# A change to a kernel

A Trainium2 kernel in raw Bass. Each change is traced through the code before it is run; then its result is given, and at the end why.

## The inputs

From the reference program:

~~~python
kernel_name = 'mk_pixart_seq_d2_seqx_r8_73e909'
~~~

The reference program's inputs, by name, type and shape:

~~~text
x: float32 [2, 512, 128]
ctx_1024: float32 [2, 77, 128]
cond_1024: float32 [2, 128]
L0_xcond_ln1_g: float32 [128]
L0_xcond_ln1_b: float32 [128]
L0_xcond_aff1_w: float32 [128, 256]
L0_xcond_aff1_b: float32 [256]
L0_xcond_ln2_g: float32 [128]
L0_xcond_ln2_b: float32 [128]
L0_xcond_aff2_w: float32 [128, 256]
L0_xcond_aff2_b: float32 [256]
L0_xcond_sa_qw: float32 [128, 128]
L0_xcond_sa_qb: float32 [128]
L0_xcond_sa_kw: float32 [128, 128]
L0_xcond_sa_kb: float32 [128]
L0_xcond_sa_vw: float32 [128, 128]
L0_xcond_sa_vb: float32 [128]
L0_xcond_sa_ow: float32 [128, 128]
L0_xcond_sa_ob: float32 [128]
L0_xcond_ca_qw: float32 [128, 128]
L0_xcond_ca_qb: float32 [128]
L0_xcond_ca_kw: float32 [128, 128]
L0_xcond_ca_kb: float32 [128]
L0_xcond_ca_vw: float32 [128, 128]
L0_xcond_ca_vb: float32 [128]
L0_xcond_ca_ow: float32 [128, 128]
L0_xcond_ca_ob: float32 [128]
L0_xcond_ffn_w1: float32 [128, 512]
L0_xcond_ffn_b1: float32 [512]
L0_xcond_ffn_w2: float32 [512, 128]
L0_xcond_ffn_b2: float32 [128]
L1_xcond_ln_gamma: float32 [128]
L1_xcond_ln_beta: float32 [128]
L1_xcond_Wq: float32 [128, 128]
L1_xcond_Wk: float32 [128, 128]
L1_xcond_Wv: float32 [128, 128]
L1_xcond_router_W: float32 [384, 3]
L1_xcond_router_b: float32 [3]
L1_xcond_e_w1: float32 [3, 384, 256]
L1_xcond_e_b1: float32 [3, 256]
L1_xcond_e_w2: float32 [3, 256, 128]
L1_xcond_e_b2: float32 [3, 128]
L1_xcond_gate_w1: float32 [384, 128]
L1_xcond_gate_b1: float32 [128]
L1_xcond_gate_w2: float32 [128, 128]
L1_xcond_gate_b2: float32 [128]
L1_xcond_out_w: float32 [128, 128]
L1_xcond_out_b: float32 [128]
~~~

## The kernel

This version passes the check below. Parts that the changes do not touch are left out, as marked.

~~~python
from contextlib import ExitStack
import concourse.bass as bass
from concourse import mybir
F32 = mybir.dt.float32
BF16 = mybir.dt.bfloat16
ALU = mybir.AluOpType
ACT = mybir.ActivationFunctionType
AX = mybir.AxisListType
B, L, D = 2, 512, 128
H, DH = 16, 8
LC = 77
DFF = 512
P = 128
QT = L // P
E, RH = 3, 256
RC = RH // P
NE = E * RC + 1
NF = DFF // P
EPS = 1e-5
SCALE = 1.0 / (DH ** 0.5)
SCALE1 = D ** -0.5
HEADS = 4
GROUPS = H // HEADS
PARTS = 3
Q_RUNS = [(0, 0, 3), (3, 1, 2), (5, 2, 1)]
K_RUNS = [(5, None, 1), (3, None, 2), (0, None, 3)]
STACK_DMAS = 16 * 3
STRIP_DMAS = 16 * 2
STACK = 6 * DH
STRIP = 64
VECTORS = [("ln1_g", 1), ("ln1_b", 1), ("aff1_b", 2), ("ln2_g", 1), ("ln2_b", 1), ("aff2_b", 2),
           ("sa_qb", 1), ("sa_kb", 1), ("sa_vb", 1), ("sa_ob", 1), ("ca_qb", 1), ("ca_kb", 1),
           ("ca_vb", 1), ("ca_ob", 1), ("ffn_b1", DFF // P), ("ffn_b2", 1), ("ln_gamma", 1),
           ("ln_beta", 1), ("e_b1", E * RC), ("gate_b1", 1), ("gate_b2", 1), ("out_b", 1),
           ("cond", B)]
EARLY = [("vec", sum(n for _, n in VECTORS)), ("aff1_w", 2 * D), ("sa_qw", D), ("sa_kw", D),
         ("sa_vw", D)]
LATE = [("ctxT", B * LC), ("ca_kw", D), ("ca_vw", D), ("Wk", D), ("WqT", D), ("Wv", D),
# ... lines 39 to 41 left out
def places(fields):
    at, out = 0, {}
    for name, n in fields:
        out[name] = at
        at += n
    return out, at
VEC_AT, _ = places(VECTORS)
EARLY_AT, EARLY_N = places(EARLY)
LATE_AT, LATE_N = places(LATE)
SELF, CROSS = 0, 1
TWO_ONES = 1 + 0x3F80 / 2 ** 23
EVENTS = (4 * QT, 4)
OPENING = 6
LEAD = 8
BLOCKS = [(kind, k) for k in range(H // 4) for kind in ("q", "k")]
BUILT = H // 4
FIRST = 4
K_SLOTS = (0, 1, 2, 0, 1, 0)
Q_SLOTS = (0, 0, 0, 1, 1, 2)
NORM_OPEN = 3
ROUND = (0, "M", 1, 2, "M", "V", "M", 3, "M")
WITH_V = ROUND.index("V")
RING = GROUPS
HIDDEN_RING = (3, 6)
def plan():
    steps = []
    units = [(kind, b, g) for kind in (SELF, CROSS) for b in range(B) for g in range(GROUPS)]
    rounds = [(u, kt) for u in units for kt in range(QT if u[0] == SELF else 1)]
# ... lines 70 to 78 left out
    def put(n, place, step):
        due.setdefault((n, place), []).append(step)
# ... lines 81 to 109 left out
    for n, step in ((3, "small_ln"), (4, "small_hidden"), (5, "small_router")):
        put(n, len(ROUND) - 1, (step,))
    put(7, 0, ("strips_x",))
    for n, (unit, kt) in enumerate(rounds):
        kind, b, g = unit
        at = units.index(unit)
        last = kt == (QT if kind == SELF else 1) - 1
# ... lines 117 to 176 left out
    steps += [("hidden_ev", 0, 0), ("router", 0), ("hidden_ev", 0, 1)]
    steps += hidden(0, 2, 3)
    steps += [("norm_back", 0, 1), ("router_probs", 0)]
    steps += hidden(0, 3, NE)
    steps += [("ffn1", 1, c) for c in range(NF)] + [("spread", 0)]
    steps += [("ffn2", 1, c) for c in range(NF)] + [("combine", 0, 0), ("norm", 1, 1)]
    steps += [("combine", 0, c) for c in range(1, 5)] + [("norm_back", 1, 1)]
    steps += [("combine", 0, c) for c in range(5, E * RC)] + [("context", 1), ("routed", 0), ("out", 0)]
    steps += [("hidden_x", 1, c) for c in range(3)] + [("context_probs", 1)]
    steps += [("hidden_x", 1, 3), ("context_value", 1), ("hidden_x", 1, 4), ("hidden_x", 1, 5)]
    steps += [("hidden_ev", 1, 0), ("router", 1)] + [("hidden_ev", 1, c) for c in range(1, 4)]
    steps += [("router_probs", 1), ("hidden_ev", 1, 4), ("hidden_ev", 1, 5), ("hidden_x", 1, 6)]
    steps += [("spread", 1), ("hidden_ev", 1, 6)]
    steps += [("combine", 1, c) for c in range(E * RC)] + [("routed", 1), ("out", 1)]
    return steps
def hidden(b, first, end):
    return [(half, b, c) for c in range(first, end) for half in ("hidden_x", "hidden_ev")]
def counts(steps):
    seen, out = {}, []
    for s in steps:
        k = s[0]
        out.append(seen.get(k, 0))
        seen[k] = out[-1] + 1
    return out
def block_program(nc, x_nat, x_T, early, late, router_b, e_b2, out_T):
    steps = plan()
    nth = counts(steps)
    TURNS = {"mrows": "mT_out", "natural": "o_out", "turn": "oT_out", "project": "x_out",
             "queries": "rest_qx", "ctx_k": "kxf_out", "ctx_v": "v1_out", "small_ln": "ln_copied",
             "small_hidden": "hidden_copied", "small_router": "router_copied"}
    bank_reader, before = [], ("v_out", 2)
    for st, n in zip(steps, nth):
        bank_reader.append(before)
# ... lines 210 to 218 left out
    ROUNDS = sum(s[0] == "scores" for s in steps) // HEADS
# ... lines 220 to 223 left out
    with ExitStack() as ctx:
        def sb(name, shape, dt=F32):
            return ctx.enter_context(nc.sbuf_tensor(name, shape, dt))
        def psum(name, shape, dt=F32):
            return ctx.enter_context(nc.psum_tensor(name, shape, dt))
        def sem(name):
            return ctx.enter_context(nc.semaphore(name))
        xn = sb("xn", [P, B * QT, D])
        xT = sb("xT", [P, B, L])
        w_early = sb("w_early", [P, EARLY_N])
        w_late = sb("w_late", [P, LATE_N])
        rb_row = sb("rb_row", [1, E])
        b2_rows = sb("b2_rows", [E, D])
        ident = sb("ident", [P, P])
        ident16 = sb("ident16", [P, P], BF16)
        ones_row = sb("ones_row", [1, P])
        pick = sb("pick", [E, E, P])
        half = sb("half", [P, B * QT])
        stats = sb("stats", [P, B * QT, 6])
        mv = sb("mv", [P, B * QT, 2])
# ... lines 244 to 247 left out
        normed = sb("normed", [P, B * QT, D])
        xnT = sb("xnT", [P, B, L])
        QS = sb("QS", [P, B, H // 2, L], BF16)
        KS = sb("KS", [P, B, H // 2, L], BF16)
        QX = sb("QX", [P, B, H // 2, L], BF16)
        KX = sb("KX", [P, H // 2, B * LC], BF16)
# ... lines 254 to 263 left out
        VS = sb("VS", [P, B * QT, H, 32])
        VX = sb("VX", [LC, B, H, 32])
        PT = sb("PT", [P, 2, HEADS, L])
# ... lines 267 to 270 left out
        U = sb("U", [P, 2, L])
        rden = sb("rden", [P, 2, QT, 8])
        O = sb("O", [P, QT, D])
        OT = sb("OT", [P, L])
# ... lines 275 to 278 left out
        hbias = sb("hbias", [P, E * RC + 1, B])
# ... lines 280 to 286 left out
        evT = sb("evT", [P, B, L])
        lg = sb("lg", [P, B, QT, E])
        rmx = sb("rmx", [P, B, QT])
        rsum = sb("rsum", [P, B, QT])
        rrec = sb("rrec", [P, B, QT])
        prT = sb("prT", [E, B, L])
        ehf = [w[:, :, :, :].rearrange("p b k t -> p (b k t)").bitcast(F32) for w in (QS, KS)]
        rtT = PT[:, 0, 0:2, :]
        gT = PT[:, 0, 2:4, :]
        dT = PT[:, 1, 0:2, :]
        S = psum("S", [P, 3, 512])
        ST = psum("ST", [P, 3, 512])
        UP = psum("UP", [P, 512])
        MB = psum("MB", [P, 512])
        MB16 = MB[:, :].bitcast(BF16)
        def bank(b, i):
            n = 4 * b + i
            if n < 4:
                return ST[:, n, :] if n < 3 else S[:, 2, :]
            return [S[:, 0, :], S[:, 1, :], UP[:, :], MB[:, :]][n - 4]
        def block_bank(n):
            if n < FIRST:
                return [ST[:, 2, :], S[:, 2, :], ST[:, 0, :], MB[:, :]][n]
            return [ST[:, 1, :], ST[:, 2, :], ST[:, 0, :]][(n - FIRST) % 3]
        def mlp_bank(b, c):
            return S[:, c % 2, :] if b == 0 else bank(b, c)
        def mlp_out_bank(b):
            return S[:, 0, :] if b == 0 else bank(b, 3)
        def eh(b, c):
            return ehf[b][:, c * L:(c + 1) * L]
        def norm_bank(site, b, i):
            return S[:, i, :] if (site, b) == (1, 0) else bank(b, i)
        def hidden_bank(b, c):
            if b == 0:
                return bank(0, c % HIDDEN_RING[0])
            return [bank(1, 0), bank(1, 1), bank(0, 2), bank(0, 3), bank(0, 0), bank(0, 1)][c % HIDDEN_RING[1]]
        def spread_bank(b, e):
            return bank(0, e) if b == 0 else [bank(1, 2), bank(1, 1), bank(0, 2)][e]
        scr_q = nc.dram_tensor("scr_q", [2 * B, 6, P, L], BF16, kind="Internal").ap()
        scr_k = nc.dram_tensor("scr_k", [B, 6, P, L], BF16, kind="Internal").ap()
        scr_kx = nc.dram_tensor("scr_kx", [6, P, B * LC], BF16, kind="Internal").ap()
        def ve(name, i=0, n=1):
            at = EARLY_AT["vec"] + VEC_AT[name] + i
            return w_early[:, at:at + n]
        def we(name, i=0, n=D):
            at = EARLY_AT[name] + i * D
            return w_early[:, at:at + n]
        def wl(name, i=0, n=D):
            at = LATE_AT[name] + i * D
            return w_late[:, at:at + n]
        names = """ld_x0 ld_x1 ld_early ld_xT ld_late ld_small ident16_set ident_set consts ones_set zeros_set
# ... lines 338 to 347 left out
            proj_ready x_out qx_ready qx1_out rest_qx qx2_out qx3_out
            n_ready n_stats n_aggr n_var n_rstd n_normed nT_ready nT_out0 nT_out1
            f_ready f_out f2_ready x3_out l_s_ready l_max l_sub l_exp l_sum l_rec l_p l_pT l_pT_out
            l_ev l_ev_out r_ready r_lg r_mx r_sub r_exp r_sum r_rec r_p r_pT r_pT_out
            e_ready e_out pb_ready e_scaled e2_ready rt_out g2_ready g_out d_ready d_out y_out
            stored""".split()
        s = {n: sem(n) for n in names}
        block = ctx.enter_context(nc.Block())
        def stack(eng, scr, dense, runs, done, parts):
            for at, first, times in runs:
                name, n = parts[times - 1 if first is None else first]
                eng.wait_ge(s[name], n)
                if first is None:
                    src = dense[:, 0:times, :]
                else:
                    src = dense[:, first:first + 1, :].to_broadcast([P, times, dense.shape[2]])
                eng.dma_start(scr[at:at + times].rearrange("i p t -> p i t"), src).then_inc(done, 16)
        def strips(eng, dst, scr, done, k0=0):
            for q in range(2):
                src = scr[:, 64 * q:64 * q + 64, :].rearrange("i (d k) t -> i d k t", d=DH)
                eng.dma_start(dst[STRIP * q:STRIP * q + STACK, k0:, :].rearrange("p k t -> p (k t)"),
                              src[:, :, k0:, :].rearrange("i d k t -> i d (k t)")).then_inc(done, 16)
        @block.sync
        def _(sp):
            sp.dma_start(xn[:, 0:QT, :], x_nat[:, 0:QT, :]).then_inc(s["ld_x0"], 16)
            sp.dma_start(w_early[:, :], early).then_inc(s["ld_early"], 16)
            sp.dma_start(xn[:, QT:B * QT, :], x_nat[:, QT:B * QT, :]).then_inc(s["ld_x1"], 16)
            sp.dma_start(w_late[:, :], late).then_inc(s["ld_late"], 16)
            sp.dma_start(xT[:, :, :], x_T).then_inc(s["ld_xT"], 16)
            sp.dma_start(rb_row[:, :], router_b).then_inc(s["ld_small"], 16)
            sp.dma_start(b2_rows[:, :], e_b2).then_inc(s["ld_small"], 16)
            for i, step in enumerate(steps):
                if step[0] == "mrows":
                    kind, b, g = step[1:]
                    n = nth[i]
                    sp.wait_ge(s["mT_out"], n + 1)
                    dst = QS if kind == SELF else QX
                    for q in range(2):
                        row = STRIP * q + STACK
                        sp.dma_start(dst[row:row + PARTS, b, 2 * g:2 * g + 2, :],
                                     mT[2 * PARTS * q:2 * PARTS * (q + 1), n % 2, :]
                                     ).then_inc(s[f"mrows_in{n % 2}"], 16)
                elif step[0] == "queries":
                    b = step[1]
                    stack(sp, scr_q[B + b], part[:, 0, :, :], Q_RUNS, s[f"stack_qx{b}"],
                          [(x, b + 1) for x in ("qx1_out", "qx2_out", "qx3_out")])
                    sp.wait_ge(s[f"stack_qx{b}"], STACK_DMAS)
                    strips(sp, QX[:, b, :, :], scr_q[B + b], s[f"strips_qx{b}"])
                elif step[0] == "stack1":
                    stack(sp, scr_q[1], part1[:, 0, :, :], Q_RUNS, s["stack_q1"], [("split1", x) for x in (1, 3, 4)])
                    stack(sp, scr_k[1], part1[:, 1, :, :], K_RUNS, s["stack_k1"], [("split1", x) for x in (5, 7, 8)])
                elif step[0] == "strips1":
                    sp.wait_ge(s["ones_set"], 3)
                    sp.wait_ge(s["stack_q1"], STACK_DMAS)
                    strips(sp, QS[:, 1, :, :], scr_q[1], s["strips_1"])
                    sp.wait_ge(s["stack_k1"], STACK_DMAS)
                    strips(sp, KS[:, 1, :, :], scr_k[1], s["strips_1"])
                elif step[0] == "stack_x":
                    stack(sp, scr_kx, partx[:, :, :], K_RUNS, s["stack_kx"], [("split_x", x) for x in (1, 3, 4)])
                elif step[0] == "strips_x":
                    sp.wait_ge(s["stack_kx"], STACK_DMAS)
                    strips(sp, KX[:, :, :], scr_kx, s["strips_kx"])
            for b in range(B):
                sp.wait_ge(s["y_out"], b + 1)
                sp.dma_start(out_T[b], dT[:, b, :]).then_inc(s["stored"], 16)
            sp.wait_ge(s["stored"], 16 * B)
        @block.gpsimd
        def _(pool):
            g = nc.gpsimd
            def select_ones(t, n, sem, pattern):
                pool.wait_ge(s["zeros_set"], n)
                g.affine_select(out=t, in_=t, compare_op=ALU.not_equal, fill=1.0, base=0, pattern=pattern,
                                channel_multiplier=1).then_inc(sem, 1)
            g.memset(ident16[:, :], 0.0).then_inc(s["zeros_set"], 1)
            select_ones(ident16[:, :], 1, s["ident16_set"], [[-1, P]])
            g.memset(selk[:, :, :, :].bitcast(F32), 0.0).then_inc(s["selk_zero"], 1)
# ... lines 424 to 438 left out
                v = t[:, :, :, :].rearrange("p a (r s j) c -> p (a r) s j c", s=2, j=HEADS)
                for sl in range(2):
                    g.memset(v[:, :, sl, :, 16 * sl + DH], 1.0).then_inc(s["ones_set"], 1)
            g.memset(pick[:, :, :], 0.0).then_inc(s["zeros_set"], 1)
            g.memset(ones_row[:, :], 1.0).then_inc(s["consts"], 1)
            select_ones(pick[:, :, :], 4, s["consts"], [[-1, E], [0, P]])
            def parts_of(full, dense, sem, n):
                g.tensor_copy(dense[:, 0, :], full).then_inc(sem, 1)
                pool.wait_ge(sem, n + 1)
                g.tensor_tensor(full, full, dense[:, 0, :], ALU.subtract).then_inc(sem, 1)
                pool.wait_ge(sem, n + 2)
                g.tensor_copy(dense[:, 1, :], full).then_inc(sem, 1)
                pool.wait_ge(sem, n + 3)
                g.tensor_tensor(dense[:, 2, :], full, dense[:, 1, :], ALU.subtract).then_inc(sem, 1)
# ... lines 453 to 498 left out
                        g.tensor_tensor(hbias[:, 0:NE - 1, b], hp[:, 0:NE - 1, b], ve("e_b1", 0, NE - 1), ALU.add)
                        g.tensor_tensor(hbias[:, NE - 1:NE, b], hp[:, NE - 1:NE, b], ve("gate_b1"), ALU.add)
# ... lines 501 to 508 left out
        def _(pe):
# ... lines 510 to 520 left out
            def turn_in(b, dst):
                for t in range(QT):
                    pe.wait_ge(s["normed_out"], b * QT + t + 1)
                    last = nc.tensor.transpose(dst[:, t * P:(t + 1) * P], normed[:, b * QT + t, :], ident[:, :])
                last.then_inc(s["normT_ready"], 1)
            def project_v(b, dst):
                for t in range(QT):
                    last = mm(dst[:, t * P:(t + 1) * P], xnT[:, b, t * P:(t + 1) * P], we("sa_vw"), start=True, stop=True)
                last.then_inc(s["v_ready"], 1)
# ... lines 530 to 533 left out
            def block_part(n, p):
                kind, k = BLOCKS[n]
                sel, j = (selq, 0) if kind == "q" else (selk, 1)
                return mm(block_bank(n), sel[:, p, k, :], part[:, j, p, :], start=(p == 0), stop=(p == PARTS - 1))
# ... lines 538 to 578 left out
            def scores(unit, kt, n, j):
                kind, b, g = unit
                if n == 0:
                    pe.wait_ge(s["block_act"], len(BLOCKS) - 1)
                m = mrows_nth[unit]
                pe.wait_ge(s[f"mrows_in{m % 2}"], 32 * (m // 2 + 1))
                k = HEADS * n + j
                if k >= 3:
                    pe.wait_ge(s["exp_out"], k - 2)
                r = slice(STRIP * (j % 2), STRIP * (j % 2) + STACK + PARTS)
                block = 2 * g + j // 2
                if kind == SELF:
                    mm(ST[:, k % 3, :], KS[r, b, block, kt * P:(kt + 1) * P], QS[r, b, block, :],
                       start=True, stop=True).then_inc(s["st_ready"], 1)
                else:
                    mm(ST[0:LC, k % 3, :], KX[r, block, b * LC:(b + 1) * LC], QX[r, b, block, :],
                       start=True, stop=True).then_inc(s["st_ready"], 1)
# ... lines 596 to 618 left out
            for i, step in enumerate(steps):
# ... lines 620 to 662 left out
                elif kind == "small_ln":
# ... lines 664 to 669 left out
                    mm(MB[:, at:at + 1], wl("sa_ow"), ve("sa_vb"), start=True, stop=True)
                    mm(MB[:, at + 1:at + 2], wl("ca_ow"), ve("ca_vb"), start=True, stop=True).then_inc(s["ln_ready"], 1)
                elif kind == "small_hidden":
                    for c in range(E * RC + 1):
                        last = mm(MB[:, B * c:B * c + B], e_w1(wl, c, 2), cond, start=True, stop=True)
                    last.then_inc(s["hidden_ready"], 1)
                elif kind == "small_router":
                    pe.wait_ge(s["consts"], 2)
                    pe.wait_ge(s["ld_small"], 32)
                    for b in range(B):
                        o = MB[:, E * b:E * b + E]
                        mm(o, cond[:, b:b + 1].to_broadcast([P, P]), router_w(w_late, 2), start=True, stop=False)
                        last = mm(o, ones_row[:, :], rb_row[:, :], start=False, stop=True)
                    last.then_inc(s["router_ready"], 1)
                elif kind == "scores":
                    scores(*step[1:])
                elif kind == "values":
                    values(*step[1:])
# ... lines 688 to 765 left out
                elif kind == "router":
                    b = step[1]
                    pe.wait_ge(s["l_ev_out"], b + 1)
                    for t in range(QT):
                        o = bank(b, 3)[:, t * E:(t + 1) * E]
                        mm(o, xnT[:, b, t * P:(t + 1) * P], router_w(w_late, 0), start=True, stop=False)
                        last = mm(o, evT[:, b, t * P:(t + 1) * P], router_w(w_late, 1), start=False, stop=True)
                    last.then_inc(s["r_ready"], 1)
                elif kind == "hidden_x":
                    b, c = step[1:]
                    if c >= HIDDEN_RING[b]:
                        pe.wait_ge(s["e_out"], b * NE + c - HIDDEN_RING[b] + 1)
                    elif b == 1 and c == 3:
                        pe.wait_ge(s["rt_out"], 1)
                    elif b == 1 and c == 4:
                        pe.wait_ge(s["g_out"], 1)
                    elif b == 1 and c == 5:
                        pe.wait_ge(s["d_out"], 1)
                    mm(hidden_bank(b, c), e_w1(wl, c, 0), xnT[:, b, :], start=True, stop=False)
                elif kind == "hidden_ev":
                    b, c = step[1:]
                    pe.wait_ge(s["l_ev_out"], b + 1)
                    mm(hidden_bank(b, c), e_w1(wl, c, 1), evT[:, b, :], start=False, stop=True).then_inc(s["e_ready"], 1)
                elif kind == "router_probs":
                    b = step[1]
                    pe.wait_ge(s["r_p"], b + 1)
                    for t in range(QT):
                        last = nc.tensor.transpose(bank(b, 3)[0:E, t * P:(t + 1) * P], lg[:, b, t, :], ident[:, :])
                    last.then_inc(s["r_pT"], 1)
                elif kind == "spread":
                    b = step[1]
                    pe.wait_ge(s["e_out"], NE if b == 0 else NE + E)
                    pe.wait_ge(s["r_pT_out"], b + 1)
                    for e in range(E):
                        mm(spread_bank(b, e), pick[:, e, :], prT[:, b, :], start=True, stop=True).then_inc(s["pb_ready"], 1)
                    mm(bank(b, 3), b2_rows[:, :], prT[:, b, :], start=True, stop=False)
                elif kind == "combine":
                    b, c = step[1:]
                    pe.wait_ge(s["e_scaled"], b * E * RC + c + 1)
                    last = mm(bank(b, 3), wl("e_w2", c), eh(b, c), start=False, stop=(c == E * RC - 1))
                    if c == E * RC - 1:
                        last.then_inc(s["e2_ready"], 1)
                elif kind == "out":
                    b = step[1]
                    pe.wait_ge(s["e_out"], (b + 1) * NE)
                    mm(bank(b, 0), wl("gate_w2"), eh(b, E * RC), start=True, stop=True).then_inc(s["g2_ready"], 1)
                    pe.wait_ge(s["rt_out"], b + 1)
                    mm(bank(b, 1), wl("out_w"), rtT[:, b, :], start=True, stop=True).then_inc(s["d_ready"], 1)
        @block.scalar
        def _(act):
            a = nc.scalar.activation
            def first_part(ps, bias, dense, out_sem):
                a(dense, ps, ACT.Identity, bias=bias).then_inc(out_sem, 1)
            act.wait_ge(s["ident16_set"], 1)
            act.wait_ge(s["selk_zero"], 1)
            for slot, p in enumerate(K_SLOTS):
                nc.scalar.copy(slot_of(selk, p, slot), dense_columns(ident16)).then_inc(s["selk_set"], 1)
            act.wait_ge(s["ld_early"], 16)
            act.wait_ge(s["aff_out"], 1)
# ... lines 825 to 852 left out
            for i, step in enumerate(steps):
# ... lines 854 to 940 left out
                elif kind == "context_value":
                    b = step[1]
                    act.wait_ge(s["l_ev"], b + 1)
                    nc.scalar.copy(evT[:, b, :], bank(b, 2)).then_inc(s["l_ev_out"], 1)
                elif kind == "router":
                    b = step[1]
                    act.wait_ge(s["r_sub"], b + 1)
                    a(lg[:, b, :, :], lg[:, b, :, :], ACT.Exp).then_inc(s["r_exp"], 1)
                elif kind == "hidden_ev":
                    b, c = step[1:]
                    act.wait_ge(s["e_ready"], nth[i] + 1)
                    a(eh(b, c), hidden_bank(b, c), ACT.Silu, bias=hbias[:, c, b:b + 1]).then_inc(s["e_out"], 1)
                elif kind == "out":
                    b = step[1]
                    act.wait_ge(s["g2_ready"], b + 1)
                    a(gT[:, b, :], bank(b, 0), ACT.Sigmoid, bias=ve("gate_b2")).then_inc(s["g_out"], 1)
        @block.vector
        def _(dve):
            v = nc.vector
# ... lines 960 to 976 left out
            def normalise_in(b):
                dve.wait_ge(s["rstd_out"], b + 1)
                for t in range(b * QT, (b + 1) * QT):
                    v.tensor_scalar(normed[:, t, :], xn[:, t, :], mv[:, t, 0:1], rstd[:, t:t + 1],
                                    ALU.subtract, ALU.mult).then_inc(s["normed_out"], 1)
# ... lines 982 to 1002 left out
            for i, step in enumerate(steps):
# ... lines 1004 to 1044 left out
                elif kind == "norm":
# ... lines 1046 to 1055 left out
                    dve.wait_ge(s["n_aggr"], n + 1)
                    v.tensor_scalar(rstd[:, b * QT:(b + 1) * QT], mv[:, b * QT:(b + 1) * QT, 1], EPS, None, ALU.add).then_inc(s["n_var"], 1)
                elif kind == "norm_back":
                    site, b = step[1:]
                    dve.wait_ge(s["n_rstd"], norm_nth[site, b] + 1)
                    for t in range(QT):
                        k = b * QT + t
                        last = v.tensor_scalar(normed[:, k, :], norm_bank(site, b, 0)[:, t * P:(t + 1) * P], mv[:, k, 0:1],
                                               rstd[:, k:k + 1], ALU.subtract, ALU.mult)
                    last.then_inc(s["n_normed"], 1)
                elif kind == "ffn2" and step[2] == NF - 1:
                    b = step[1]
                    dve.wait_ge(s["f2_ready"], b + 1)
                    v.scalar_tensor_tensor(xT[:, b, :], mlp_out_bank(b), ve("ffn_b2"), xT[:, b, :], ALU.add, ALU.add).then_inc(s["x3_out"], 1)
                elif kind == "context":
                    b = step[1]
# ... lines 1072 to 1090 left out
                    v.tensor_reduce(rmx[:, b, :], lg[:, b, :, :], AX.X, ALU.max).then_inc(s["r_mx"], 1)
                    dve.wait_ge(s["r_mx"], b + 1)
                    v.tensor_tensor(lg[:, b, :, :], lg[:, b, :, :], rmx[:, b, :].unsqueeze(2).to_broadcast([P, QT, E]), ALU.subtract).then_inc(s["r_sub"], 1)
                elif kind == "router_probs":
                    b = step[1]
                    dve.wait_ge(s["r_exp"], b + 1)
                    v.tensor_reduce(rsum[:, b, :], lg[:, b, :, :], AX.X, ALU.add).then_inc(s["r_sum"], 1)
                    dve.wait_ge(s["r_sum"], b + 1)
                    v.reciprocal(rrec[:, b, :], rsum[:, b, :]).then_inc(s["r_rec"], 1)
                    dve.wait_ge(s["r_rec"], b + 1)
                    v.tensor_tensor(lg[:, b, :, :], lg[:, b, :, :], rrec[:, b, :].unsqueeze(2).to_broadcast([P, QT, E]), ALU.mult).then_inc(s["r_p"], 1)
                    dve.wait_ge(s["r_pT"], b + 1)
                    v.tensor_copy(prT[:, b, :], bank(b, 3)[0:E, :]).then_inc(s["r_pT_out"], 1)
                elif kind == "spread":
                    b = step[1]
                    for e in range(E):
                        dve.wait_ge(s["pb_ready"], b * E + e + 1)
                        for c in range(RC):
                            k = e * RC + c
                            dve.wait_ge(s["e_out"], b * NE + k + 1)
                            v.tensor_tensor(eh(b, k), eh(b, k), spread_bank(b, e), ALU.mult).then_inc(s["e_scaled"], 1)
                elif kind == "routed":
                    b = step[1]
                    dve.wait_ge(s["e2_ready"], b + 1)
                    v.tensor_copy(rtT[:, b, :], bank(b, 3)).then_inc(s["rt_out"], 1)
                elif kind == "out":
                    b = step[1]
                    dve.wait_ge(s["d_ready"], b + 1)
                    dve.wait_ge(s["g_out"], b + 1)
                    v.scalar_tensor_tensor(dT[:, b, :], bank(b, 1), ve("out_b"), gT[:, b, :], ALU.add, ALU.mult).then_inc(s["d_out"], 1)
                    dve.wait_ge(s["d_out"], b + 1)
                    v.tensor_tensor(dT[:, b, :], dT[:, b, :], xT[:, b, :], ALU.add).then_inc(s["y_out"], 1)
def e_w1(wl, c, part):
    if c == E * RC:
        return wl("gate_w1", part)
    return wl("e_w1", (part * E + c // RC) * RC + c % RC)
def router_w(w_late, part):
    at = LATE_AT["router_W"] + part * E
    return w_late[:, at:at + E]
def slot_of(sel, p, slot):
    return sel[:, p, :, :].rearrange("p k (q c) -> p k q c", q=2)[:, :, :, slot * DH:(slot + 1) * DH]
def dense_columns(ident16):
    return ident16[:, :].rearrange("p (q d k) -> p k q d", q=2, d=DH)
def last_round(steps, gather):
    _, kind, b, r = gather
    return max(s[3] for s in steps if s[0] == "values" and s[1] == (kind, b, 2 * r + 1))
def modulation(dve, v, s, aff, lnA, lnB, ps, ve, site, bias, g, bb, out_sem):
    for i in range(2):
        last = v.tensor_scalar(aff[:, site, i, :], ps[:, B * i:B * i + B], ve(bias, i), None, ALU.add)
# ... lines 1140 to 1145 left out
def kernel(**inputs):
# ... lines 1147 to 1155 left out
    for k in ("sa", "ca"):
        a[k + "_vw"], a[k + "_vb"], a[k + "_ow"] = a[k + "_vw"][:, order], a[k + "_vb"][order], a[k + "_ow"][order]
    def wide(w):
        n = w.shape[0] // P
        return w.reshape(n, P, -1).transpose(1, 0, 2).reshape(P, -1)
    vec = np.concatenate([(a["cond_1024"] if n == "cond" else a[n]).reshape(k, P).T for n, k in VECTORS], axis=1)
    late = dict(a, ctxT=a["ctx_1024"].reshape(B * LC, D).T, WqT=a["Wq"].T, ffn_w2=wide(a["ffn_w2"]),
                router_W=wide(a["router_W"]), gate_w1=wide(a["gate_w1"]),
                e_w1=a["e_w1"].reshape(E, 3, P, RH).transpose(2, 1, 0, 3).reshape(P, -1),
                e_w2=wide(a["e_w2"].reshape(E * RH, D)))
    feeds = {
        "x_nat": a["x"].reshape(B * QT, P, D).transpose(1, 0, 2),
        "x_T": a["x"].transpose(2, 0, 1),
        "early": np.concatenate([vec if n == "vec" else a[n] for n, _ in EARLY], axis=1),
        "late": np.concatenate([late[n] for n, _ in LATE], axis=1),
        "router_b": a["router_b"].reshape(1, E),
        "e_b2": a["e_b2"],
    }
    feeds = {k: np.ascontiguousarray(v) for k, v in feeds.items()}
    nc = bacc.Bacc("TRN2", target_bir_lowering=False, num_devices=1)
    args = [nc.dram_tensor(k, v.shape, mybir.dt.from_np(v.dtype), kind="ExternalInput").ap() for k, v in feeds.items()]
    out = nc.dram_tensor("out_T", (B, D, L), F32, kind="ExternalOutput").ap()
    block_program(nc, *args, out)
    got = run(nc, [feeds], core_ids=[0]).results[0]["out_T"]
    return np.ascontiguousarray(got.transpose(0, 2, 1))
~~~

## The check

Each version is built for the chip and then run in the instruction-level simulator with its race detector on. The run must end, and the outputs must be finite and agree with the reference within bounds. A version can fail by a data race, a semaphore race, a deadlock, NaN or inf, wrong values, a read of memory that it has not written, or a refusal by the build. The simulator fills memory that was never written with NaN and refuses most reads of bytes that still belong to an earlier tile.

## Change 1, to the kernel above

~~~diff
--- before.py
+++ after.py
@@ -31,7 +31,7 @@
 VECTORS = [("ln1_g", 1), ("ln1_b", 1), ("aff1_b", 2), ("ln2_g", 1), ("ln2_b", 1), ("aff2_b", 2),
            ("sa_qb", 1), ("sa_kb", 1), ("sa_vb", 1), ("sa_ob", 1), ("ca_qb", 1), ("ca_kb", 1),
            ("ca_vb", 1), ("ca_ob", 1), ("ffn_b1", DFF // P), ("ffn_b2", 1), ("ln_gamma", 1),
-           ("ln_beta", 1), ("e_b1", E * RC), ("gate_b1", 1), ("gate_b2", 1), ("out_b", 1),
+           ("ln_beta", 1), ("e_b1", E * RC), ("gate_b1", 1), ("e_b2", E),
            ("cond", B)]
 EARLY = [("vec", sum(n for _, n in VECTORS)), ("aff1_w", 2 * D), ("sa_qw", D), ("sa_kw", D),
          ("sa_vw", D)]
@@ -63,6 +63,7 @@
 WITH_V = ROUND.index("V")
 RING = GROUPS
 HIDDEN_RING = (3, 6)
+CHUNKS = (NE - 1,) + tuple(range(NE - 1))
 def plan():
     steps = []
     units = [(kind, b, g) for kind in (SELF, CROSS) for b in range(B) for g in range(GROUPS)]
@@ -110,6 +111,8 @@
     for n, step in ((3, "small_ln"), (4, "small_hidden"), (5, "small_router")):
         put(n, len(ROUND) - 1, (step,))
     put(7, 0, ("strips_x",))
+    for n in range(3):
+        put(11 + n, len(ROUND) - 1, ("fold", n))
     for n, (unit, kt) in enumerate(rounds):
         kind, b, g = unit
         at = units.index(unit)
@@ -177,17 +180,17 @@
     steps += [("hidden_ev", 0, 0), ("router", 0), ("hidden_ev", 0, 1)]
     steps += hidden(0, 2, 3)
     steps += [("norm_back", 0, 1), ("router_probs", 0)]
-    steps += hidden(0, 3, NE)
-    steps += [("ffn1", 1, c) for c in range(NF)] + [("spread", 0)]
-    steps += [("ffn2", 1, c) for c in range(NF)] + [("combine", 0, 0), ("norm", 1, 1)]
-    steps += [("combine", 0, c) for c in range(1, 5)] + [("norm_back", 1, 1)]
-    steps += [("combine", 0, c) for c in range(5, E * RC)] + [("context", 1), ("routed", 0), ("out", 0)]
+    steps += hidden(0, 3, 4) + [("gate", 0)]
+    steps += [("ffn1", 1, c) for c in range(NF)]
+    steps += hidden(0, 4, 5) + [("expert", 0, 0)]
+    steps += [("ffn2", 1, c) for c in range(NF)]
+    steps += hidden(0, 5, 6) + [("tanh", 0), ("norm", 1, 1)] + hidden(0, 6, 7)
+    steps += [("expert", 0, 1), ("norm_back", 1, 1), ("expert", 0, 2), ("context", 1), ("out", 0)]
     steps += [("hidden_x", 1, c) for c in range(3)] + [("context_probs", 1)]
     steps += [("hidden_x", 1, 3), ("context_value", 1), ("hidden_x", 1, 4), ("hidden_x", 1, 5)]
-    steps += [("hidden_ev", 1, 0), ("router", 1)] + [("hidden_ev", 1, c) for c in range(1, 4)]
-    steps += [("router_probs", 1), ("hidden_ev", 1, 4), ("hidden_ev", 1, 5), ("hidden_x", 1, 6)]
-    steps += [("spread", 1), ("hidden_ev", 1, 6)]
-    steps += [("combine", 1, c) for c in range(E * RC)] + [("routed", 1), ("out", 1)]
+    steps += [("hidden_ev", 1, 0), ("router", 1), ("hidden_ev", 1, 1), ("hidden_ev", 1, 2), ("router_probs", 1)]
+    steps += [("gate", 1), ("hidden_ev", 1, 3), ("expert", 1, 0), ("hidden_ev", 1, 4), ("tanh", 1), ("hidden_x", 1, 6)]
+    steps += [("hidden_ev", 1, 5), ("expert", 1, 1), ("hidden_ev", 1, 6), ("expert", 1, 2), ("out", 1)]
     return steps
 def hidden(b, first, end):
     return [(half, b, c) for c in range(first, end) for half in ("hidden_x", "hidden_ev")]
@@ -198,12 +201,12 @@
         out.append(seen.get(k, 0))
         seen[k] = out[-1] + 1
     return out
-def block_program(nc, x_nat, x_T, early, late, router_b, e_b2, out_T):
+def block_program(nc, x_nat, x_T, early, late, router_b, rows, out):
     steps = plan()
     nth = counts(steps)
     TURNS = {"mrows": "mT_out", "natural": "o_out", "turn": "oT_out", "project": "x_out",
              "queries": "rest_qx", "ctx_k": "kxf_out", "ctx_v": "v1_out", "small_ln": "ln_copied",
-             "small_hidden": "hidden_copied", "small_router": "router_copied"}
+             "small_hidden": "hidden_copied", "small_router": "router_copied", "fold": "fold_out"}
     bank_reader, before = [], ("v_out", 2)
     for st, n in zip(steps, nth):
         bank_reader.append(before)
@@ -233,11 +236,11 @@
         w_early = sb("w_early", [P, EARLY_N])
         w_late = sb("w_late", [P, LATE_N])
         rb_row = sb("rb_row", [1, E])
-        b2_rows = sb("b2_rows", [E, D])
+        wide_rows = sb("wide_rows", [P, 2, D])
+        b2f = sb("b2f", [P, E, D])
         ident = sb("ident", [P, P])
         ident16 = sb("ident16", [P, P], BF16)
         ones_row = sb("ones_row", [1, P])
-        pick = sb("pick", [E, E, P])
         half = sb("half", [P, B * QT])
         stats = sb("stats", [P, B * QT, 6])
         mv = sb("mv", [P, B * QT, 2])
@@ -289,11 +292,10 @@
         rmx = sb("rmx", [P, B, QT])
         rsum = sb("rsum", [P, B, QT])
         rrec = sb("rrec", [P, B, QT])
-        prT = sb("prT", [E, B, L])
         ehf = [w[:, :, :, :].rearrange("p b k t -> p (b k t)").bitcast(F32) for w in (QS, KS)]
-        rtT = PT[:, 0, 0:2, :]
+        acc = PT[:, 0, 0:2, :]
         gT = PT[:, 0, 2:4, :]
-        dT = PT[:, 1, 0:2, :]
+        y = PT[:, 1, 0:2, :]
         S = psum("S", [P, 3, 512])
         ST = psum("ST", [P, 3, 512])
         UP = psum("UP", [P, 512])
@@ -320,8 +322,10 @@
             if b == 0:
                 return bank(0, c % HIDDEN_RING[0])
             return [bank(1, 0), bank(1, 1), bank(0, 2), bank(0, 3), bank(0, 0), bank(0, 1)][c % HIDDEN_RING[1]]
-        def spread_bank(b, e):
-            return bank(0, e) if b == 0 else [bank(1, 2), bank(1, 1), bank(0, 2)][e]
+        def expert_bank(b, e):
+            return [bank(0, 3), bank(0, 1), bank(0, 2)][e] if b == 0 else [bank(1, 3), bank(1, 1), bank(0, 2)][e]
+        def gate_bank(b):
+            return bank(0, 3) if b == 0 else bank(1, 2)
         scr_q = nc.dram_tensor("scr_q", [2 * B, 6, P, L], BF16, kind="Internal").ap()
         scr_k = nc.dram_tensor("scr_k", [B, 6, P, L], BF16, kind="Internal").ap()
         scr_kx = nc.dram_tensor("scr_kx", [6, P, B * LC], BF16, kind="Internal").ap()
@@ -348,8 +352,9 @@
             proj_ready x_out qx_ready qx1_out rest_qx qx2_out qx3_out
             n_ready n_stats n_aggr n_var n_rstd n_normed nT_ready nT_out0 nT_out1
             f_ready f_out f2_ready x3_out l_s_ready l_max l_sub l_exp l_sum l_rec l_p l_pT l_pT_out
-            l_ev l_ev_out r_ready r_lg r_mx r_sub r_exp r_sum r_rec r_p r_pT r_pT_out
-            e_ready e_out pb_ready e_scaled e2_ready rt_out g2_ready g_out d_ready d_out y_out
+            l_ev l_ev_out r_ready r_lg r_mx r_sub r_exp r_sum r_rec r_p
+            fold_ready fold_out x3_nat a0_step a0_out
+            e_ready e_out gate_ready gate_sum gate_out expert_ready acc_step acc_out t_out y_out
             stored""".split()
         s = {n: sem(n) for n in names}
         block = ctx.enter_context(nc.Block())
@@ -375,7 +380,7 @@
             sp.dma_start(w_late[:, :], late).then_inc(s["ld_late"], 16)
             sp.dma_start(xT[:, :, :], x_T).then_inc(s["ld_xT"], 16)
             sp.dma_start(rb_row[:, :], router_b).then_inc(s["ld_small"], 16)
-            sp.dma_start(b2_rows[:, :], e_b2).then_inc(s["ld_small"], 16)
+            sp.dma_start(wide_rows[:, :, :], rows).then_inc(s["ld_small"], 16)
             for i, step in enumerate(steps):
                 if step[0] == "mrows":
                     kind, b, g = step[1:]
@@ -408,9 +413,12 @@
                     sp.wait_ge(s["stack_kx"], STACK_DMAS)
                     strips(sp, KX[:, :, :], scr_kx, s["strips_kx"])
             for b in range(B):
-                sp.wait_ge(s["y_out"], b + 1)
-                sp.dma_start(out_T[b], dT[:, b, :]).then_inc(s["stored"], 16)
-            sp.wait_ge(s["stored"], 16 * B)
+                for half in range(2):
+                    sp.wait_ge(s["y_out"], 2 * b + half + 1)
+                    sp.dma_start(out[b, half * L // 2:(half + 1) * L // 2, :].rearrange("(t p) d -> p t d", p=P),
+                                 y[:, b, half * L // 2:(half + 1) * L // 2].rearrange("p (t d) -> p t d", d=D)
+                                 ).then_inc(s["stored"], 16)
+            sp.wait_ge(s["stored"], 2 * 16 * B)
         @block.gpsimd
         def _(pool):
             g = nc.gpsimd
@@ -439,9 +447,7 @@
                 v = t[:, :, :, :].rearrange("p a (r s j) c -> p (a r) s j c", s=2, j=HEADS)
                 for sl in range(2):
                     g.memset(v[:, :, sl, :, 16 * sl + DH], 1.0).then_inc(s["ones_set"], 1)
-            g.memset(pick[:, :, :], 0.0).then_inc(s["zeros_set"], 1)
             g.memset(ones_row[:, :], 1.0).then_inc(s["consts"], 1)
-            select_ones(pick[:, :, :], 4, s["consts"], [[-1, E], [0, P]])
             def parts_of(full, dense, sem, n):
                 g.tensor_copy(dense[:, 0, :], full).then_inc(sem, 1)
                 pool.wait_ge(sem, n + 1)
@@ -674,13 +680,22 @@
                         last = mm(MB[:, B * c:B * c + B], e_w1(wl, c, 2), cond, start=True, stop=True)
                     last.then_inc(s["hidden_ready"], 1)
                 elif kind == "small_router":
-                    pe.wait_ge(s["consts"], 2)
+                    pe.wait_ge(s["consts"], 1)
                     pe.wait_ge(s["ld_small"], 32)
                     for b in range(B):
                         o = MB[:, E * b:E * b + E]
                         mm(o, cond[:, b:b + 1].to_broadcast([P, P]), router_w(w_late, 2), start=True, stop=False)
                         last = mm(o, ones_row[:, :], rb_row[:, :], start=False, stop=True)
                     last.then_inc(s["router_ready"], 1)
+                elif kind == "fold":
+                    part_of = step[1]
+                    if part_of < 2:
+                        for c in range(4 * part_of, min(4 * part_of + 4, E * RC)):
+                            last = mm(MB[:, c % 4 * D:(c % 4 + 1) * D], wl("e_w2", c), wl("out_w"), start=True, stop=True)
+                    else:
+                        for e in range(E):
+                            last = mm(MB[:, e * D:(e + 1) * D], ve("e_b2", e).to_broadcast([P, P]), wl("out_w"), start=True, stop=True)
+                    last.then_inc(s["fold_ready"], 1)
                 elif kind == "scores":
                     scores(*step[1:])
                 elif kind == "values":
@@ -772,45 +787,35 @@
                         last = mm(o, evT[:, b, t * P:(t + 1) * P], router_w(w_late, 1), start=False, stop=True)
                     last.then_inc(s["r_ready"], 1)
                 elif kind == "hidden_x":
-                    b, c = step[1:]
-                    if c >= HIDDEN_RING[b]:
-                        pe.wait_ge(s["e_out"], b * NE + c - HIDDEN_RING[b] + 1)
-                    elif b == 1 and c == 3:
-                        pe.wait_ge(s["rt_out"], 1)
-                    elif b == 1 and c == 4:
-                        pe.wait_ge(s["g_out"], 1)
-                    elif b == 1 and c == 5:
-                        pe.wait_ge(s["d_out"], 1)
-                    mm(hidden_bank(b, c), e_w1(wl, c, 0), xnT[:, b, :], start=True, stop=False)
+                    b, at = step[1:]
+                    if at >= HIDDEN_RING[b]:
+                        pe.wait_ge(s["e_out"], b * NE + at - HIDDEN_RING[b] + 1)
+                    elif b == 1 and at >= 2:
+                        pe.wait_ge(*((s["acc_out"], 3), (s["acc_out"], 1), (s["e_out"], NE), (s["acc_out"], 2))[at - 2])
+                    mm(hidden_bank(b, at), e_w1(wl, CHUNKS[at], 0), xnT[:, b, :], start=True, stop=False)
                 elif kind == "hidden_ev":
-                    b, c = step[1:]
+                    b, at = step[1:]
                     pe.wait_ge(s["l_ev_out"], b + 1)
-                    mm(hidden_bank(b, c), e_w1(wl, c, 1), evT[:, b, :], start=False, stop=True).then_inc(s["e_ready"], 1)
-                elif kind == "router_probs":
-                    b = step[1]
-                    pe.wait_ge(s["r_p"], b + 1)
-                    for t in range(QT):
-                        last = nc.tensor.transpose(bank(b, 3)[0:E, t * P:(t + 1) * P], lg[:, b, t, :], ident[:, :])
-                    last.then_inc(s["r_pT"], 1)
-                elif kind == "spread":
-                    b = step[1]
-                    pe.wait_ge(s["e_out"], NE if b == 0 else NE + E)
-                    pe.wait_ge(s["r_pT_out"], b + 1)
-                    for e in range(E):
-                        mm(spread_bank(b, e), pick[:, e, :], prT[:, b, :], start=True, stop=True).then_inc(s["pb_ready"], 1)
-                    mm(bank(b, 3), b2_rows[:, :], prT[:, b, :], start=True, stop=False)
-                elif kind == "combine":
-                    b, c = step[1:]
-                    pe.wait_ge(s["e_scaled"], b * E * RC + c + 1)
-                    last = mm(bank(b, 3), wl("e_w2", c), eh(b, c), start=False, stop=(c == E * RC - 1))
-                    if c == E * RC - 1:
-                        last.then_inc(s["e2_ready"], 1)
-                elif kind == "out":
-                    b = step[1]
-                    pe.wait_ge(s["e_out"], (b + 1) * NE)
-                    mm(bank(b, 0), wl("gate_w2"), eh(b, E * RC), start=True, stop=True).then_inc(s["g2_ready"], 1)
-                    pe.wait_ge(s["rt_out"], b + 1)
-                    mm(bank(b, 1), wl("out_w"), rtT[:, b, :], start=True, stop=True).then_inc(s["d_ready"], 1)
+                    mm(hidden_bank(b, at), e_w1(wl, CHUNKS[at], 1), evT[:, b, :], start=False, stop=True).then_inc(s["e_ready"], 1)
+                elif kind == "gate":
+                    b = step[1]
+                    pe.wait_ge(s["e_out"], b * NE + 1)
+                    if b == 0:
+                        pe.wait_ge(s["r_lg"], 1)
+                    for t in range(QT):
+                        last = mm(gate_bank(b)[:, t * D:(t + 1) * D], eh(b, NE - 1)[:, t * P:(t + 1) * P], wl("gate_w2"), start=True, stop=True)
+                    last.then_inc(s["gate_ready"], 1)
+                elif kind == "expert":
+                    b, e = step[1:]
+                    if e == 0:
+                        pe.wait_ge(s["fold_out"], 3)
+                        pe.wait_ge(*((s["gate_sum"], 1), (s["r_lg"], B))[b])
+                    pe.wait_ge(s["e_out"], b * NE + CHUNKS.index(RC * e + RC - 1) + 1)
+                    for t in range(QT):
+                        for r in range(RC):
+                            last = mm(expert_bank(b, e)[:, t * D:(t + 1) * D], eh(b, RC * e + r)[:, t * P:(t + 1) * P],
+                                      wl("e_w2", RC * e + r), start=(r == 0), stop=(r == RC - 1))
+                    last.then_inc(s["expert_ready"], 1)
         @block.scalar
         def _(act):
             a = nc.scalar.activation
@@ -947,13 +952,22 @@
                     act.wait_ge(s["r_sub"], b + 1)
                     a(lg[:, b, :, :], lg[:, b, :, :], ACT.Exp).then_inc(s["r_exp"], 1)
                 elif kind == "hidden_ev":
-                    b, c = step[1:]
+                    b, at = step[1:]
+                    c = CHUNKS[at]
                     act.wait_ge(s["e_ready"], nth[i] + 1)
-                    a(eh(b, c), hidden_bank(b, c), ACT.Silu, bias=hbias[:, c, b:b + 1]).then_inc(s["e_out"], 1)
-                elif kind == "out":
-                    b = step[1]
-                    act.wait_ge(s["g2_ready"], b + 1)
-                    a(gT[:, b, :], bank(b, 0), ACT.Sigmoid, bias=ve("gate_b2")).then_inc(s["g_out"], 1)
+                    a(eh(b, c), hidden_bank(b, at), ACT.Silu, bias=hbias[:, c, b:b + 1]).then_inc(s["e_out"], 1)
+                elif kind == "fold" and step[1] < 2:
+                    at, n = 4 * step[1], min(4, E * RC - 4 * step[1]) * D
+                    act.wait_ge(s["fold_ready"], step[1] + 1)
+                    nc.scalar.copy(wl("e_w2", at, n), MB[:, 0:n]).then_inc(s["fold_out"], 1)
+                elif kind == "norm" and step[1] == 1:
+                    b = step[2]
+                    act.wait_ge(s["n_ready"], nth[i] + 1)
+                    nc.scalar.copy(xn[:, b * QT:(b + 1) * QT, :], norm_bank(1, b, 0).rearrange("p (t d) -> p t d", d=D)).then_inc(s["x3_nat"], 1)
+                elif kind == "tanh":
+                    b = step[1]
+                    act.wait_ge(s["gate_sum"], b + 1)
+                    a(gT[:, b, :], gT[:, b, :], ACT.Tanh, scale=0.5).then_inc(s["gate_out"], 1)
         @block.vector
         def _(dve):
             v = nc.vector
@@ -1099,27 +1113,47 @@
                     v.reciprocal(rrec[:, b, :], rsum[:, b, :]).then_inc(s["r_rec"], 1)
                     dve.wait_ge(s["r_rec"], b + 1)
                     v.tensor_tensor(lg[:, b, :, :], lg[:, b, :, :], rrec[:, b, :].unsqueeze(2).to_broadcast([P, QT, E]), ALU.mult).then_inc(s["r_p"], 1)
-                    dve.wait_ge(s["r_pT"], b + 1)
-                    v.tensor_copy(prT[:, b, :], bank(b, 3)[0:E, :]).then_inc(s["r_pT_out"], 1)
-                elif kind == "spread":
-                    b = step[1]
-                    for e in range(E):
-                        dve.wait_ge(s["pb_ready"], b * E + e + 1)
-                        for c in range(RC):
-                            k = e * RC + c
-                            dve.wait_ge(s["e_out"], b * NE + k + 1)
-                            v.tensor_tensor(eh(b, k), eh(b, k), spread_bank(b, e), ALU.mult).then_inc(s["e_scaled"], 1)
-                elif kind == "routed":
-                    b = step[1]
-                    dve.wait_ge(s["e2_ready"], b + 1)
-                    v.tensor_copy(rtT[:, b, :], bank(b, 3)).then_inc(s["rt_out"], 1)
+                    dve.wait_ge(s["r_p"], b + 1)
+                    dve.wait_ge(s["fold_out"], 3)
+                    for t in range(QT):
+                        last = v.tensor_scalar(acc[:, b, t * D:(t + 1) * D], b2f[:, 0, :], lg[:, b, t, 0:1], None, ALU.mult)
+                    last.then_inc(s["a0_step"], 1)
+                    for e in range(1, E):
+                        dve.wait_ge(s["a0_step"], 2 * b + e)
+                        for t in range(QT):
+                            at = acc[:, b, t * D:(t + 1) * D]
+                            last = v.scalar_tensor_tensor(at, b2f[:, e, :], lg[:, b, t, e:e + 1], at, ALU.mult, ALU.add)
+                        last.then_inc(s["a0_step" if e < E - 1 else "a0_out"], 1)
+                elif kind == "fold" and step[1] == 2:
+                    dve.wait_ge(s["fold_ready"], 3)
+                    dve.wait_ge(s["ld_small"], 32)
+                    v.tensor_tensor(b2f[:, :, :], MB[:, 0:E * D].rearrange("p (e d) -> p e d", e=E),
+                                    wide_rows[:, 1, :].unsqueeze(1).to_broadcast([P, E, D]), ALU.add).then_inc(s["fold_out"], 1)
+                elif kind == "gate":
+                    b = step[1]
+                    dve.wait_ge(s["gate_ready"], b + 1)
+                    v.tensor_tensor(gT[:, b, :].rearrange("p (t d) -> p t d", d=D), gate_bank(b).rearrange("p (t d) -> p t d", d=D),
+                                    wide_rows[:, 0, :].unsqueeze(1).to_broadcast([P, QT, D]), ALU.add).then_inc(s["gate_sum"], 1)
+                elif kind == "expert":
+                    b, e = step[1:]
+                    dve.wait_ge(s["expert_ready"], b * E + e + 1)
+                    dve.wait_ge(*((s["a0_out"], b + 1) if e == 0 else (s["acc_out"], b * E + e)))
+                    for t in range(QT):
+                        at = acc[:, b, t * D:(t + 1) * D]
+                        last = v.scalar_tensor_tensor(at, expert_bank(b, e)[:, t * D:(t + 1) * D], lg[:, b, t, e:e + 1], at, ALU.mult, ALU.add)
+                    last.then_inc(s["acc_out"], 1)
                 elif kind == "out":
                     b = step[1]
-                    dve.wait_ge(s["d_ready"], b + 1)
-                    dve.wait_ge(s["g_out"], b + 1)
-                    v.scalar_tensor_tensor(dT[:, b, :], bank(b, 1), ve("out_b"), gT[:, b, :], ALU.add, ALU.mult).then_inc(s["d_out"], 1)
-                    dve.wait_ge(s["d_out"], b + 1)
-                    v.tensor_tensor(dT[:, b, :], dT[:, b, :], xT[:, b, :], ALU.add).then_inc(s["y_out"], 1)
+                    dve.wait_ge(s["acc_out"], E * (b + 1))
+                    dve.wait_ge(s["gate_out"], b + 1)
+                    halves = [slice(h * L // 2, (h + 1) * L // 2) for h in range(2)]
+                    for h in halves:
+                        v.scalar_tensor_tensor(y[:, b, h], gT[:, b, h], 1.0, acc[:, b, h], ALU.add, ALU.mult).then_inc(s["t_out"], 1)
+                    dve.wait_ge(s["x3_nat"], b + 1)
+                    for n, h in enumerate(halves):
+                        dve.wait_ge(s["t_out"], 2 * b + n + 1)
+                        v.scalar_tensor_tensor(y[:, b, h].rearrange("p (t d) -> p t d", d=D), y[:, b, h].rearrange("p (t d) -> p t d", d=D),
+                                               0.5, xn[:, b * QT + 2 * n:b * QT + 2 * n + 2, :], ALU.mult, ALU.add).then_inc(s["y_out"], 1)
 def e_w1(wl, c, part):
     if c == E * RC:
         return wl("gate_w1", part)
@@ -1162,19 +1196,19 @@
     late = dict(a, ctxT=a["ctx_1024"].reshape(B * LC, D).T, WqT=a["Wq"].T, ffn_w2=wide(a["ffn_w2"]),
                 router_W=wide(a["router_W"]), gate_w1=wide(a["gate_w1"]),
                 e_w1=a["e_w1"].reshape(E, 3, P, RH).transpose(2, 1, 0, 3).reshape(P, -1),
-                e_w2=wide(a["e_w2"].reshape(E * RH, D)))
+                e_w2=a["e_w2"].reshape(E * RH, D).T)
     feeds = {
         "x_nat": a["x"].reshape(B * QT, P, D).transpose(1, 0, 2),
         "x_T": a["x"].transpose(2, 0, 1),
         "early": np.concatenate([vec if n == "vec" else a[n] for n, _ in EARLY], axis=1),
         "late": np.concatenate([late[n] for n, _ in LATE], axis=1),
         "router_b": a["router_b"].reshape(1, E),
-        "e_b2": a["e_b2"],
+        "rows": np.broadcast_to(np.stack([a["gate_b2"], a["out_b"]]), (P, 2, D)),
     }
     feeds = {k: np.ascontiguousarray(v) for k, v in feeds.items()}
     nc = bacc.Bacc("TRN2", target_bir_lowering=False, num_devices=1)
     args = [nc.dram_tensor(k, v.shape, mybir.dt.from_np(v.dtype), kind="ExternalInput").ap() for k, v in feeds.items()]
-    out = nc.dram_tensor("out_T", (B, D, L), F32, kind="ExternalOutput").ap()
+    out = nc.dram_tensor("out_T", (B, L, D), F32, kind="ExternalOutput").ap()
     block_program(nc, *args, out)
     got = run(nc, [feeds], core_ids=[0]).results[0]["out_T"]
-    return np.ascontiguousarray(got.transpose(0, 2, 1))
+    return np.ascontiguousarray(got)
~~~

### Trace

1. The hunks in order.
- `VECTORS`: `gate_b2`, `out_b` go, `("e_b2", E)` arrives; one column more.
- `CHUNKS` = (6,0,1,2,3,4,5); `plan` gains `fold` 0..2 after rounds 11..13, and a new tail.
- Signature and `TURNS`: `rows`, `out`, `fold_out`.
- SBUF: `b2_rows`, `pick`, `prT` go; `wide_rows`, `b2f` arrive; `acc`, `gT`, `y` lie over `PT`.
- `expert_bank`, `gate_bank` replace `spread_bank`; the semaphore list changes.
- Sync: a `rows` load and stores of half outputs.
- Pool: `pick` and one `consts` increment go.
- PE: `fold`, `gate`, `expert`, reordered hidden chunks; transposes, `spread`, `combine`, `out` go.
- ACT: `fold` copies, an `xn` copy at `norm` site 1, `tanh`.
- DVE: `b2f`, `acc`, `gate`, `expert`, new `out`.
- Host: `e_w2` transposed, `rows`, output `(B, L, D)`.

2. Space and names. Removed per partition: 512 + 1536 + 4096 bytes. Added: 1024 + 1536 plus one 4-byte column. SBUF shrinks. Semaphores change by 12 added against 10 removed; `acc_step` is merely unused. Printed uses of `ve("gate_b2")`, `ve("out_b")` and `prT` are all removed. The loop variable `half` in sync is local to that function and hides the tensor only there. The removed `pick` memset was `zeros_set` number 4, which only `select_ones(pick…, 4, …)` awaited in print; `consts` now reaches 1 and `small_router` waits for 1.

3. `fold` arithmetic. `e_w2` is now [D, 768], so `wl("e_w2", c)` is [d, r], and `mm` gives chunk c of e_w2 times out_w, [r, dout]. Fold 0 writes MB columns 0..511 for c = 0..3; fold 1 writes 0..255 for c = 4, 5. ACT writes `wl("e_w2", 0, 512)`, then `wl("e_w2", 4, 256)`. Does the copy overwrite weights still being read? It waits `fold_ready` 1 or 2, on the last matmul of the fold, and PE matmuls complete in program order. Fold 2 multiplies broadcast `e_b2` by `out_w`, and DVE adds `out_b` from `wide_rows[:, 1, :]` after `ld_small` 32. Adding out_b to every expert is right because the probabilities sum to 1.

4. MB turnover and `fold_out`. ACT supplies increments 1 and 2, DVE the third. Could DVE arrive early? It waits `fold_ready` 3, the third PE fold. The generic MB wait from `bank_reader` is left out, but `small_hidden` and `small_router` write MB with no printed wait for the bank and have entries in `TURNS`, as `fold` now has. The exact lines of `plan` and `bank_reader` are unseen and stay unjudged.

5. Hidden ring, b = 0: at = 0..6 goes to ST0, ST1, ST2, ST0, ST1, ST2, ST0. At 3 waits `e_out` 1, at 6 waits 4; each frees the right bank. ACT uses `CHUNKS[at]` for `eh` and `hbias`, PE for `e_w1`; all agree. `ehf` holds 4096 fp32, eight chunks, enough for index 6.

6. `gate` 0 writes S2, held by router logits: it waits `r_lg` 1, and `e_out` 1 for `eh(0, 6)`. `expert` (0,0) reuses S2 after `gate_sum` 1, with `e_out` >= index(1)+1 = 3. `expert` (0,1) takes ST1 after `e_out` 5, so at 4 has been evacuated. `expert` (0,2) takes ST2 after `e_out` 7, so at 5 has been evacuated. Each column range starts and stops its accumulation before the next starts, so clearing bits over the bank harms nothing.

7. b = 1. Banks for at 0..6: S0, S1, ST2, S2, ST0, ST1, S0. At 2 waits `acc_out` 3 (ST2 read), at 3 `acc_out` 1 (S2), at 4 `e_out` 7 (ST0), at 5 `acc_out` 2 (ST1), at 6 `e_out` 8. `gate` 1 uses UP, whose context value was copied before `l_ev_out` 2, awaited by `hidden_ev` (1,0). `expert` (1,0) uses MB after `r_lg` 2, `expert` (1,1) uses S1 after `e_out` 12, `expert` (1,2) uses ST2 after 14. Every target's last reader is covered.

8. Deadlock. PE `hidden_x` (1,2) needs `acc_out` 3; DVE reaches `expert` (0,2) before `context` 1, and its input `expert_ready` 3 was issued earlier on PE. At `expert` (1,0) PE needs `e_out` 10, three chunks already issued; at (1,1) 12, five already issued; at (1,2) 14, all issued. ACT `tanh` 1 needs `gate_sum` 2, whose DVE step follows `router_probs` 1, itself fed by the earlier ACT `router` 1. No cycle appears.

9. Accumulator. For b = 0 `a0_step` goes 1, 2 with waits 1, 2; for b = 1 it goes 3, 4 with waits 3, 4; then `a0_out`. `expert` waits `a0_out` b+1, then `acc_out` 1, 2 or 4, 5. An increment sits on the last of four `t` instructions; the Trainium skill's PSUM page gives VectorE a strict FIFO queue. The `scalar_tensor_tensor` has one PSUM input, a [P, 1] scalar and an SBUF input, all starting at partition 0: legal.

10. `PT` reuse earlier than before. `acc` 0 is now written at `router_probs` 0. Could attention still read `PT`? DVE has passed `norm_back` (0,1), which depends on batch 1's attention residual being projected. That data chain puts the last values matmul before the write.

11. The `xn` copy. ACT waits `n_ready`, writes natural-layout x3 over `xn`, whose printed use is the initial normalisation. Can PE overwrite S0 first? After `norm` (1,1), `expert` (0,2) waits `e_out` 7, whose ACT activation `hidden_ev` (0,6) follows the copy in ACT's FIFO; `hidden_x` (1,0) comes after it. For batch 0, `norm_bank(0, 1, 0)` is also S0 and that step lies in left-out plan lines; whether ACT has passed its copy by then is not printed. Also, an earlier hidden ACT branch on `norm` cannot be excluded.

12. Same-bank readers. After the same `n_ready`, DVE's statistics probably read S0 while ACT copies it. The skill's PSUM page counts reads by two engines on one bank and quadrant as a collision on the chip. No writer is involved, so the values have no ordering hazard; whether the detector reports read against read is not shown. This remains the main risk.

13. Output. DVE forms (tanh(z/2)+1)·acc, then 0.5 times that plus x3: sigmoid gating plus residual. `t_out` waits are 1, 2 and 3, 4; `y_out` 1..4. Half n uses `xn` tiles b·4+2n and the next, and the store rearrangement has token t·128+p. `stored` totals 64, matching `2 * 16 * B`.

14. Weighing. No printed dependency, bank or value is broken. The riskiest new access is ACT's read of `norm_bank(1, b, 0)`; its overwrite in batch 1 is closed by `pe.wait_ge(s["e_out"], …)` in `expert` (0,2), while the read beside DVE leaves a residual chance of B. The forecast is a pass.

Verdict before the run: it passes the check (chance of passing: 75 in 100).

### Result

The version failed with a data race.

~~~text
PsumBankConflict: PSUM bank conflict (core 0): Activation READ(S) and the earlier DVE READ(S) both use PSUM bank 0, partitions 0-31, and nothing orders them: the earlier instruction is DVE instruction #250 and engine Activation is only synchronized with DVE instructions through #246.
Prior Instruction I-3377 : DVE BNStats out=[dt.float32@stats_set+18:[[48, 128], [1, 6]]] in=[dt.float32@S_set+384:[[1536, 128], [1, 128]]]  update:S[n_stats]++1
Current Instruction I-2815 : ACT TensorCopy wait:S[n_ready]>=2 out=[dt.float32@xn_set:[[1024, 128], [1, 512]]] in=[dt.float32@S_set:[[1536, 128], [1, 512]]]  update:S[x3_nat]++1
~~~

## Trying a fix

Step 12 found this: DVE's `BNStats` #250 reads bank 0 while ACT's `TensorCopy`, waiting only `n_ready` 2, is synchronized through #246. The copy needs `n_var`, incremented once per `norm`. DVE's `norm_back` rereads `norm_bank(1, b, 0)`, so site 1 must also await `x3_nat`.

~~~diff
--- before.py
+++ after.py
@@ -964,4 +964,5 @@
                     b = step[2]
                     act.wait_ge(s["n_ready"], nth[i] + 1)
+                    act.wait_ge(s["n_var"], nth[i] + 1)
                     nc.scalar.copy(xn[:, b * QT:(b + 1) * QT, :], norm_bank(1, b, 0).rearrange("p (t d) -> p t d", d=D)).then_inc(s["x3_nat"], 1)
                 elif kind == "tanh":
@@ -1073,4 +1074,6 @@
                     site, b = step[1:]
                     dve.wait_ge(s["n_rstd"], norm_nth[site, b] + 1)
+                    if site == 1:
+                        dve.wait_ge(s["x3_nat"], b + 1)
                     for t in range(QT):
                         k = b * QT + t
~~~

The copy now sits between DVE's statistics and its `norm_back` reads, and PE's later writes of bank 0 follow through `n_normed`. `x3_nat` counts 1 and 2, matching b + 1, and no space or semaphore is added. ACT reaches `norm` before DVE needs `norm_back`, so no cycle appears if the hidden plan keeps that order. The other risk is a second fault that the first one hid in the new tail; a pass is likely. Chance of passing: 82 in 100.

The patched version passed the check.

The pass confirms that `n_var` orders the copy after the statistics. It adds slightly more order than needed, since the copy also waits for the aggregation and the `EPS` addition. The `x3_nat` hunk was not tested alone, and its "must" rests on left-out lines that raise `n_rstd`. That PE's later writes of bank 0 follow through `n_normed` rests on left-out lines too. The fault is cured by ordering, giving up overlap of the copy with DVE's reads of the bank; the patched version was not run on a chip.

## Why change 1 failed

The rule is that two engines may not use one PSUM bank and quadrant at once, two reads included. The check enforces it, and the Trainium skill's PSUM page states it. Before the change the printed lines have DVE alone reading this bank at site 1, so the rule had no pair of reads by two engines there. A chip would be harmed if the reads overlapped: that page reports `PSUM_COLLISION` for a ScalarE read with a VectorE read, mostly with wrong data for the readers.

The trace in hindsight. Step 12 found the pair, then let it go: "No writer is involved, so the values have no ordering hazard". That is false by the PSUM page the step itself leaned on: colliding readers mostly get wrong data. The check's list does not name a bank conflict, but the page already makes overlapping reads a fault, so "whether the detector reports read against read is not shown" was weak ground for a pass. Step 14 then ranked it as "a residual chance of B", and its "No printed dependency, bank or value is broken" is false: nothing orders the two reads of bank 0.

No step visited the second reader: the printed `norm_back` reads `norm_bank(site, b, 0)` after `n_rstd`, with no wait on `x3_nat`. The message does not name that pair, and the lines that raise `n_rstd` are left out, so whether it was unordered is not shown. The patched version orders that read after the copy in any case.

To carry over. When a change adds an access to a PSUM bank and quadrant that another engine also accesses, look for an order, direct or through other waits, between it and each access of that engine, before and after; two reads conflict too when nothing orders them.
